# A change to a kernel

A Trainium2 kernel in Tile for eight cores. Each change is traced through the code before it is run; then its result is given, and at the end why.

## The inputs

From the reference program:

~~~python
kernel_name = 'mk_vit_tower_d1_tok_img768_r4_859951'
~~~

The reference program's inputs, by name, type and shape, before any split over the cores:

~~~text
x: bfloat16 [16, 3, 112, 112]
L0_tok_conv_w: bfloat16 [192, 3, 16, 16]
L0_tok_conv_b: bfloat16 [192]
L0_tok_pos_table: bfloat16 [1024, 192]
L0_attn_W_Q: bfloat16 [12, 192, 64]
L0_attn_b_Q: bfloat16 [12, 64]
L0_attn_W_K: bfloat16 [12, 192, 64]
L0_attn_b_K: bfloat16 [12, 64]
L0_attn_W_V: bfloat16 [12, 192, 64]
L0_attn_b_V: bfloat16 [12, 64]
L0_attn_W_O: bfloat16 [12, 64, 192]
L0_attn_b_O: bfloat16 [192]
L0_ffn_gate_w: bfloat16 [8, 192]
L0_ffn_w13: bfloat16 [8, 1024, 192]
L0_ffn_w2: bfloat16 [8, 192, 512]
L0_ffn_norm_w: bfloat16 [8, 192]
~~~

## The kernel

This version passes the check below.

~~~python
import numpy as np
import ml_dtypes
import concourse.bass as bass
from concourse import mybir
F32 = mybir.dt.float32
BF16 = mybir.dt.bfloat16
ALU = mybir.AluOpType
ACTF = mybir.ActivationFunctionType
AX = mybir.AxisListType
G8 = [list(range(8))]
NEG = -100000.0
CAP = 245.0
EPS_LN = 1e-5
EPS_RMS = 1e-6
C_MS, C_TRI, C_VAL = 0, 49, 177
C_N = 178
def input_shard_spec():
    r = ("core_a", "core_b", "hbm")
    return {
        "x": (r, None, None, None),
        "L0_ffn_w13": (r, None, None),
        "L0_ffn_w2": (r, None, None),
        "L0_ffn_norm_w": (r, None),
    }
def _consts():
    c = np.zeros((128, C_N), np.float32)
    valid = np.zeros(128, bool)
    order = np.full(128, -1)
    for b in range(2):
        for t in range(49):
            valid[64 * b + t] = True
            order[64 * b + t] = 49 * b + t
    for b in range(2):
        for a in range(64):
            for k in range(49):
                c[64 * b + a, C_MS + k] = 0.0 if (k <= a or a >= 49) else NEG
    for t1 in range(128):
        for t in range(128):
            if valid[t1] and valid[t] and order[t1] < order[t]:
                c[t1, C_TRI + t] = 1.0
    c[:, C_VAL] = valid
    return c.astype(ml_dtypes.bfloat16)
def _sel():
    c = np.zeros((7, 7, 128), np.float32)
    for jj, j in enumerate([0, 2, 4, 6, 1, 3, 5]):
        for i in range(7):
            for b in range(2):
                c[jj, i, 64 * b + 7 * i + j] = 1.0
    return c.reshape(7, -1).astype(ml_dtypes.bfloat16)
def kernel(tc, ins, outs):
    nc = tc.nc
    out = outs[0]
    cst_d = nc.inline_tensor(_consts(), name="kconsts")
    id_d = nc.inline_tensor(np.eye(128, dtype=np.float32).astype(ml_dtypes.bfloat16), name="kident")
    sel_d = nc.inline_tensor(_sel(), name="ksel")
    rt = np.zeros((8, 8), np.float32)
    for p in range(8):
        rt[p, :p] = 1.0
    rank_d = nc.inline_tensor(rt, name="krank")
    ET = mybir.EngineType
    with tc.tile_pool(name="sb", bufs=1) as sb, tc.tile_pool(
        name="ps", bufs=1, space=bass.MemoryType.PSUM
    ) as ps, tc.manual_schedule(engines={ET.PE, ET.DVE, ET.Activation, ET.SP}):
        def bank(i, shape, dt, name):
            return ps.tile(shape, dt, name=name, tag="b%d" % i)
        X = sb.tile([84, 8, 7, 16], BF16, name="X")
        X2 = sb.tile([84, 7, 8, 16], BF16, name="X2")
        cwn = sb.tile([96, 2, 768], BF16, name="cwn")
        identt = sb.tile([128, 128], BF16, name="identt")
        selt = sb.tile([7, 7, 128], BF16, name="selt")
        cst = sb.tile([128, C_N], BF16, name="cst")
        w13n = sb.tile([128, 8, 192], BF16, name="w13n")
        w2n = sb.tile([96, 2, 512], BF16, name="w2n")
        nwn = sb.tile([1, 192], BF16, name="nwn")
        posn = sb.tile([7, 7, 192], BF16, name="posn")
        cbn = sb.tile([1, 192], BF16, name="cbn")
        wq = [sb.tile([97, 2, 768], BF16, name="wq%d" % i) for i in range(3)]
        wo = sb.tile([128, 6, 192], BF16, name="wo")
        bo = sb.tile([1, 192], BF16, name="bo")
        gwn = sb.tile([8, 192], BF16, name="gwn")
        rankrow = sb.tile([1, 8], F32, name="rankrow")
        def load_w(eng, i, c):
            W = ins["L0_attn_W_" + "QKV"[i]]
            eng.dma_start(
                out=wq[i][0:96, c, :].rearrange("p (h m) -> p h m", h=12),
                in_=W[:, 96 * c:96 * c + 96, :].rearrange("h d m -> d h m"),
            )
        def load_b(eng, i):
            eng.dma_start(
                out=wq[i][96:97, 1, :],
                in_=ins["L0_attn_b_" + "QKV"[i]][:, :].rearrange("(o h) m -> o (h m)", o=1),
            )
        nc.sync.dma_start(
            out=X[:].rearrange("p a b c -> p (a b c)"),
            in_=ins["x"][:, :, :, :].rearrange("b c (i y) w -> (b c i) (y w)", i=14),
        )
        nc.sync.dma_start(out=identt[:], in_=id_d[:, :])
        pv = ins["L0_tok_pos_table"][:, :]
        for jp, (j0, nj) in enumerate(((0, 4), (4, 3))):
            for ip, (i0, ni) in enumerate(((0, 4), (1, 3))):
                src = bass.AP(
                    tensor=pv.tensor,
                    offset=pv.offset + (ip * 4 * 32 + jp * 4) * 192,
                    ap=[[9 * 192, nj], [9 * 32 * 192, ni], [1, 192]],
                )
                (nc.sync, nc.gpsimd)[jp].dma_start(out=posn[j0:j0 + nj, i0:7:2, :], in_=src)
        nc.scalar.dma_start(
            out=cwn[:],
            in_=ins["L0_tok_conv_w"][:, :, :, :].rearrange("(c p) i a b -> p c (i a b)", c=2),
        )
        nc.scalar.dma_start(out=selt[:].rearrange("a b c -> a (b c)"), in_=sel_d[:, :])
        nc.scalar.dma_start(out=cbn[:], in_=ins["L0_tok_conv_b"][:].unsqueeze(0))
        nc.scalar.dma_start(
            out=w13n[:], in_=ins["L0_ffn_w13"][0, :, :].rearrange("(p c) d -> p c d", c=8)
        )
        load_w(nc.scalar, 0, 0)
        load_w(nc.scalar, 0, 1)
        nc.sync.dma_start(out=nwn[:], in_=ins["L0_ffn_norm_w"][:, :])
        load_w(nc.sync, 1, 0)
        load_w(nc.sync, 1, 1)
        load_b(nc.gpsimd, 0)
        load_b(nc.gpsimd, 1)
        nc.gpsimd.dma_start(out=cst[:], in_=cst_d[:, :])
        load_b(nc.gpsimd, 2)
        nc.gpsimd.dma_start(out=gwn[:], in_=ins["L0_ffn_gate_w"][:, :])
        nc.gpsimd.dma_start(out=bo[:], in_=ins["L0_attn_b_O"][:].unsqueeze(0))
        nc.sync.dma_start(
            out=w2n[:], in_=ins["L0_ffn_w2"][0, :, :].rearrange("(c p) h -> p c h", p=96)
        )
        load_w(nc.sync, 2, 0)
        load_w(nc.sync, 2, 1)
        nc.sync.dma_start(
            out=wo[:],
            in_=ins["L0_attn_W_O"][:, :, :].rearrange("(p two) m d -> (two m) p d", two=2),
        )
        pid = nc.sync.partition_id()
        nc.sync.dma_start(out=rankrow[:], in_=rank_d[bass.ds(pid, 1), :])
        nc.scalar.preload_act_table(ACTF.Exp)
        ident = identt[:]
        ones = sb.tile([128, 128], BF16, name="ones")
        onesf = sb.tile([1, 128], F32, name="onesf")
        mhalf = sb.tile([128, 1], F32, name="mhalf")
        phalf = sb.tile([128, 1], F32, name="phalf")
        pT = sb.tile([128, 6, 128], BF16, name="pT")
        xTh = sb.tile([97, 2, 113], BF16, name="xTh")
        xTl = sb.tile([96, 2, 113], BF16, name="xTl")
        identf = sb.tile([128, 128], F32, name="identf")
        identc = identf[:].rearrange("p (b t) -> p b t", b=2)[:, :, 0:49]
        diag = sb.tile([128, 2, 49], F32, name="diag")
        hc = sb.tile([128, 192], F32, name="hc")
        zTf = sb.tile([96, 2, 128], F32, name="zTf")
        zTh = sb.tile([128, 6, 128], BF16, name="zTh")
        zTl = sb.tile([128, 6, 128], BF16, name="zTl")
        Pf = sb.tile([128, 12, 64], F32, name="Pf")
        V = sb.tile([128, 2, 6, 64], F32, name="V")
        act = [sb.tile([128, 4, 128], BF16, name="act%d" % i) for i in range(2)]
        nc.vector.memset(ones[:], 1.0)
        nc.vector.memset(pT[:], 0.0)
        nc.vector.memset(xTh[:], 0.0)
        nc.vector.memset(xTl[:], 0.0)
        nc.vector.memset(xTh[96:97, :, :], 1.0)
        nc.vector.memset(onesf[:], 1.0)
        nc.vector.memset(mhalf[:], -0.5)
        nc.vector.memset(phalf[:], 0.5)
        nc.gpsimd.memset(Pf[:], 0.0)
        nc.gpsimd.memset(zTh[:], 0.0)
        nc.gpsimd.memset(zTl[:], 0.0)
        nc.gpsimd.memset(zTf[:], 0.0)
        for a in act:
            nc.gpsimd.memset(a[:], 0.0)
        ndum = [0]
        def warm(bk, n, cols=512):
            t = bank(bk, [128, 512], F32, "dm%d" % ndum[0])
            ndum[0] += 1
            for _ in range(n):
                nc.tensor.matmul(
                    t[:, 0:cols], ones[:], ones[:, 0:1].to_broadcast([128, cols]),
                    start=True, stop=True,
                    skip_group_check=True,
                )
        warm(7, 7)
        Xv = X[:].rearrange("p y j x -> p j y x")
        nc.vector.tensor_copy(X2[:], Xv)
        nc.vector.tensor_copy(identf[:], ident)
        xp = bank(2, [128, 7, 84], BF16, "xp")
        for j in range(7):
            nc.tensor.transpose(
                xp[:, j, :], X2[:, j, :, :].rearrange("p y x -> p (y x)"), ident[0:84, 0:84]
            )
        wTs = sb.tile([128, 6, 192], BF16, name="wTs")
        ct = [bank(0, [128, 3, 192], BF16, "cwT0"), bank(1, [128, 3, 192], BF16, "cwT1")]
        for kk in range(6):
            for c in range(2):
                nc.tensor.transpose(
                    ct[kk // 3][:, kk % 3, 96 * c:96 * c + 96],
                    cwn[:, c, 128 * kk:128 * kk + 128],
                    ident[0:96, 0:96],
                )
        for hf in range(2):
            for b in range(2):
                src = xp[:].rearrange("p j (b c i h) -> p b h c i j", b=2, c=3, h=2)[:, b, hf]
                dst = pT[:].rearrange("p (c h) t -> p c h t", h=2)[:, :, hf, 64 * b:64 * b + 49]
                dst = dst.rearrange("p c (i j) -> p c i j", j=7)
                if b == 0:
                    nc.vector.tensor_copy(dst, src)
                else:
                    nc.scalar.copy(dst, src)
        nc.vector.tensor_copy(wTs[:, 0:3, :], ct[0][:])
        nc.scalar.copy(wTs[:, 3:6, :], ct[1][:])
        nws = sb.tile([96, 2], F32, name="nws")
        mine13 = sb.tile([96, 2, 1024], BF16, name="mine13")
        mine2 = sb.tile([128, 4, 192], BF16, name="mine2")
        every13 = sb.tile([96, 8, 2, 1024], BF16, name="every13")
        every2 = sb.tile([128, 8, 4, 192], BF16, name="every2")
        nwp = bank(7, [96, 2], F32, "nwp")
        for c in range(2):
            nc.tensor.matmul(
                nwp[:, c:c + 1], nwn[0:1, 96 * c:96 * c + 96], ones[0:1, 0:1], start=True, stop=True
            )
        w13T = [bank(5 + c, [96, 8, 128], BF16, "w13T%d" % c) for c in range(2)]
        def tr13(c):
            for k in range(8):
                nc.tensor.transpose(w13T[c][:, k, :], w13n[:, k, 96 * c:96 * c + 96], ident)
        def evac13(c):
            src = w13T[c][:].rearrange("p k (g q) -> p g k q", g=2)
            dst = mine13[:, c, :].rearrange("p (g k q) -> p g k q", g=2, k=8)
            return dst, src
        nc.vector.tensor_copy(nws[:], nwp[:])
        warm(7, 2)
        tr13(0)
        tr13(1)
        hp = bank(3, [128, 192], F32, "hp")
        nc.tensor.matmul(hp[:], ones[0:1, :], cbn[:], start=True, stop=False)
        for i in range(7):
            nc.tensor.matmul(hp[:], selt[:, i, :], posn[:, i, :], start=False, stop=False)
        for k in range(6):
            nc.tensor.matmul(hp[:], pT[:, k, :], wTs[:, k, :], start=False, stop=(k == 5))
        for c in range(2):
            d13, s13 = evac13(c)
            nc.scalar.mul(d13, s13, nws[:, c:c + 1])
        h = sb.tile([128, 192], F32, name="h")
        st = sb.tile([128, 6], F32, name="st")
        mv = sb.tile([128, 2], F32, name="mv")
        rstd = sb.tile([128, 1], F32, name="rstd")
        nc.vector.bn_stats(st[:], hp[:])
        nc.vector.bn_aggr(mv[:], st[:])
        nc.vector.tensor_scalar_add(rstd[:], mv[:, 1:2], EPS_LN)
        nc.gpsimd.tensor_tensor(rstd[:], rstd[:], mhalf[:], ALU.pow)
        nc.vector.tensor_scalar(hc[:], hp[:], mv[:, 0:1], None, ALU.subtract)
        nc.vector.tensor_scalar(diag[:], identc, rstd[:], None, ALU.mult)
        nc.scalar.copy(h[:], hp[:])
        warm(4, 3)
        t2 = bank(0, [128, 4, 192], BF16, "w2T")
        for k in range(4):
            for c2 in range(2):
                for c in range(2):
                    nc.tensor.transpose(
                        t2[64 * c2:64 * c2 + 64, k, 96 * c:96 * c + 96],
                        w2n[:, c, 2 * k + c2:512:8], ident[0:96, 0:96],
                    )
        warm(4, 3)
        xTp = bank(7, [96, 2, 98], F32, "xTp")
        for c in range(2):
            nc.tensor.matmul(
                xTp[:, c, :], hc[:, 96 * c:96 * c + 96],
                diag[:].rearrange("p b t -> p (b t)"), start=True, stop=True,
            )
        warm(4, 1)
        nc.scalar.copy(xTh[0:96, :, 0:98], xTp[:])
        nc.scalar.copy(mine2[:], t2[:])
        nc.vector.tensor_tensor(xTl[:, :, 0:98], xTp[:], xTh[0:96, :, 0:98], ALU.subtract)
        xparts = ((xTh, 0, 96), (xTh, 1, 97), (xTl, 0, 96), (xTl, 1, 96))
        qT = sb.tile([128, 6, 98], F32, name="qT")
        kT = sb.tile([128, 6, 98], F32, name="kT")
        for which, dst, banks in ((0, qT, (1, 5)), (1, kT, (2, 4))):
            ts = [bank(banks[half], [128, 3, 98], F32, "qk%d%d" % (which, half)) for half in range(2)]
            for g in range(2):
                for half in range(2):
                    for p3 in range(3):
                        p = 3 * half + p3
                        for i in (2 * g, 2 * g + 1):
                            xs, c, K = xparts[i]
                            nc.tensor.matmul(
                                ts[half][:, p3, :], wq[which][0:K, c, 128 * p:128 * p + 128],
                                xs[0:K, c, 0:98],
                                start=(i == 0 and p3 == 0), stop=(i == 3), skip_group_check=True,
                            )
            d0, d1 = dst[:, 0:3, :], dst[:, 3:6, :]
            if which == 0:
                nc.vector.tensor_scalar_mul(d0, ts[0][:], 0.125)
                nc.scalar.mul(d1, ts[1][:], 0.125)
            else:
                nc.vector.tensor_copy(d0, ts[0][:])
                nc.scalar.copy(d1, ts[1][:])
        maskS = cst[:, C_MS:C_MS + 49].unsqueeze(1).to_broadcast([128, 6, 49])
        negm = sb.tile([128, 2, 6], BF16, name="negm")
        ssum = sb.tile([128, 6, 2], F32, name="ssum")
        rsum = sb.tile([128, 12], F32, name="rsum")
        sc = [bank(3, [128, 6, 49], F32, "sc0"), bank(7, [128, 6, 49], F32, "sc1")]
        for r in range(2):
            nc.tensor.matmul(sc[r][:], ident, maskS, start=True, stop=False, skip_group_check=True)
        warm(6, 1)
        for p in range(6):
            for r in range(2):
                for b in range(2):
                    nc.tensor.matmul(
                        sc[r][64 * b:64 * b + 49, p, :],
                        qT[64 * r:64 * r + 64, p, 49 * b:49 * b + 49],
                        kT[64 * r:64 * r + 64, p, 49 * b:49 * b + 49],
                        start=False, stop=True, skip_group_check=True,
                    )
        for r in range(2):
            nc.vector.tensor_reduce(negm[:, r, :], sc[r][:], axis=AX.X, op=ALU.max, negate=True)
        vb = [bank(b, [128, 6, 64], F32, "v%d" % b) for b in range(2)]
        wv = [wq[2][:, c, :].rearrange("k (p r m) -> k p r m", p=6, r=2) for c in range(2)]
        def vmm(b, i):
            xs, c, K = xparts[i]
            for r in range(2):
                nc.tensor.matmul(
                    vb[b][64 * r:64 * r + 64, :, :], xs[0:K, c, 49 * b:49 * b + 64],
                    wv[c][0:K, :, r, :], start=(i == 0), stop=(i == 3), skip_group_check=True,
                )
        Pv = Pf[:].rearrange("q (p r) k -> q p r k", r=2)
        def fold(r):
            nc.tensor.matmul(
                sc[r][:], ident, negm[:, r, :].unsqueeze(2).to_broadcast([128, 6, 49]),
                start=False, stop=True, skip_group_check=True,
            )
        vmm(0, 0)
        vmm(0, 1)
        fold(0)
        nc.scalar.activation(Pv[:, :, 0, 0:49], sc[0][:], ACTF.Exp)
        vmm(0, 2)
        fold(1)
        nc.scalar.activation(Pv[:, :, 1, 0:49], sc[1][:], ACTF.Exp)
        vmm(0, 3)
        nc.scalar.copy(V[:, 0], vb[0][:])
        for i in range(4):
            vmm(1, i)
        nc.scalar.copy(V[:, 1], vb[1][:])
        nc.vector.tensor_reduce(ssum[:, :, 0], Pv[:, :, 0, 0:49], axis=AX.X, op=ALU.add)
        nc.vector.tensor_reduce(ssum[:, :, 1], Pv[:, :, 1, 0:49], axis=AX.X, op=ALU.add)
        nc.vector.reciprocal(rsum[:], ssum[:].rearrange("q p r -> q (p r)"))
        PTp = [bank(2, [128, 3, 128], F32, "PTp0"), bank(4, [128, 3, 128], F32, "PTp1")]
        PT = sb.tile([128, 6, 2, 49], F32, name="PT")
        for j in range(3):
            nc.vector.tensor_tensor(
                Pf[:, 4 * j:4 * j + 4, 0:49], Pf[:, 4 * j:4 * j + 4, 0:49],
                rsum[:, 4 * j:4 * j + 4].unsqueeze(2).to_broadcast([128, 4, 49]), ALU.mult,
            )
            for p in (2 * j, 2 * j + 1):
                nc.tensor.transpose(
                    PTp[p // 3][:, p % 3, :],
                    Pf[:, 2 * p:2 * p + 2, :].rearrange("q a k -> q (a k)"), identf[:],
                )
        for hf, cp in ((0, nc.scalar.copy), (1, nc.vector.tensor_copy)):
            cp(
                PT[:, 3 * hf:3 * hf + 3],
                PTp[hf][:].rearrange("k p (b t) -> k p b t", b=2)[:, :, :, 0:49],
            )
        gwp = bank(3, [96, 2, 8], BF16, "gwp")
        gwT = sb.tile([96, 2, 8], F32, name="gwT")
        for c in range(2):
            nc.tensor.transpose(gwp[:, c, :], gwn[:, 96 * c:96 * c + 96], ident[0:8, 0:8])
        warm(6, 1)
        with tc.collective(
            replica_groups=G8, shared_outs=[every13[:], every2[:]], sems=2, stream="w"
        ) as cc:
            cc.remote_dma_broadcast_einops(
                every13[:].rearrange("p r c h -> p r (c h)"),
                mine13[:].rearrange("p c h -> p (c h)"),
                remote_sem=cc.sems[0], repeat="R p f -> S p R f",
            )
            cc.remote_dma_broadcast_einops(
                every2[:].rearrange("p r c h -> p r (c h)"),
                mine2[:].rearrange("p c h -> p (c h)"),
                remote_sem=cc.sems[1], repeat="R p f -> S p R f",
            )
            cc.wait_inc(cc.sems[0], 16, acquire=[every13[:]])
            cc.wait_inc(cc.sems[1], 16, acquire=[every2[:]])
        zp = [bank((6, 5)[hf], [128, 3, 2, 49], F32, "zp%d" % hf) for hf in range(2)]
        def zmm(r, p, b, first):
            nc.tensor.matmul(
                zp[p // 3][64 * r:64 * r + 64, p % 3, b, :],
                V[64 * r:64 * r + 49, b, p, :], PT[64 * r:64 * r + 49, p, b, :],
                start=first, stop=True, skip_group_check=True,
            )
        for step in range(2):
            for p3 in range(3):
                for b in range(2):
                    for r in range(2):
                        zmm(r, 3 * (r ^ step) + p3, b, p3 == 0 and b == 0)
            if step == 0:
                at = bank(0, [128, 192], F32, "at")
                nc.tensor.matmul(
                    at[:, 0:64], ones[:], ones[:, 0:64], start=True, stop=False,
                    skip_group_check=True,
                )
        nc.tensor.matmul(
            at[:], ones[0:1, :], bo[:], start=True, stop=False, skip_group_check=True
        )
        nc.tensor.matmul(
            at[:], identf[:], h[:], start=False, stop=False, skip_group_check=True
        )
        nc.vector.tensor_copy(gwT[:], gwp[:])
        for hf in range(2):
            zh = zTh[:, 3 * hf:3 * hf + 3, :].rearrange("m p (b t) -> m p b t", b=2)[:, :, :, 0:49]
            zl = zTl[:, 3 * hf:3 * hf + 3, :].rearrange("m p (b t) -> m p b t", b=2)[:, :, :, 0:49]
            nc.scalar.copy(zh, zp[hf][:])
            nc.vector.tensor_tensor(zl, zp[hf][:], zh, ALU.subtract)
        for hf, zz in ((0, zTh), (1, zTh), (0, zTl), (1, zTl)):
            for p in range(3 * hf, 3 * hf + 3):
                nc.tensor.matmul(
                    at[:], zz[:, p, :], wo[:, p, :], start=False,
                    stop=(zz is zTl and p == 5), skip_group_check=True,
                )
        nc.scalar.preload_act_table(ACTF.Silu)
        warm(2, 7)
        h2 = sb.tile([128, 192], F32, name="h2")
        st2 = sb.tile([128, 6], F32, name="st2")
        mv2 = sb.tile([128, 2], F32, name="mv2")
        va = sb.tile([128, 1], F32, name="va")
        s2 = sb.tile([128, 1], F32, name="s2")
        ve2 = sb.tile([128, 1], F32, name="ve2")
        rve = sb.tile([128, 1], F32, name="rve")
        q2 = sb.tile([128, 1], F32, name="q2")
        invr = sb.tile([128, 1], F32, name="invr")
        zTb = sb.tile([96, 2, 98], BF16, name="zTb")
        nc.vector.bn_stats(st2[:], at[:])
        nc.vector.bn_aggr(mv2[:], st2[:])
        nc.vector.tensor_scalar(
            va[:], mv2[:, 1:2], 1.0 + EPS_RMS / 4, EPS_RMS / 4 * EPS_LN, ALU.mult, ALU.add
        )
        nc.gpsimd.tensor_tensor(s2[:], va[:], mhalf[:], ALU.pow)
        hc2 = sb.tile([128, 192], F32, name="hc2")
        diag2 = sb.tile([128, 2, 49], F32, name="diag2")
        nc.vector.tensor_scalar(hc2[:], at[:], mv2[:, 0:1], None, ALU.subtract)
        nc.vector.tensor_scalar(diag2[:], identc, s2[:], None, ALU.mult)
        nc.scalar.copy(h2[:], at[:])
        nc.vector.tensor_scalar_add(ve2[:], mv2[:, 1:2], EPS_LN)
        nc.vector.reciprocal(rve[:], ve2[:])
        nc.vector.tensor_mul(q2[:], va[:], rve[:])
        nc.gpsimd.tensor_tensor(invr[:], q2[:], phalf[:], ALU.pow)
        z2p = bank(1, [96, 2, 98], F32, "z2p")
        for c in range(2):
            nc.tensor.matmul(
                z2p[:, c, :], hc2[:, 96 * c:96 * c + 96],
                diag2[:].rearrange("p b t -> p (b t)"), start=True, stop=True,
            )
        warm(2, 1)
        nc.vector.tensor_copy(zTb[:], z2p[:])
        nc.scalar.copy(
            zTf[:].rearrange("p c (b t) -> p c b t", b=2)[:, :, :, 0:49],
            z2p[:].rearrange("p c (b t) -> p c b t", b=2),
        )
        lg = bank(7, [128, 8], F32, "lg")
        l = sb.tile([128, 8], F32, name="l")
        mx = sb.tile([128, 8], F32, name="mx")
        sel = sb.tile([128, 8], BF16, name="sel")
        cnt = sb.tile([1, 8], F32, name="cnt")
        cnts = sb.tile([1, 8, 8], F32, name="cnts")
        nb = sb.tile([128, 1], F32, name="nb")
        th = sb.tile([128, 8], F32, name="th")
        wgt = sb.tile([128, 8], F32, name="wgt")
        oc = sb.tile([1, 8, 8], F32, name="oc")
        offs = sb.tile([1, 8], F32, name="offs")
        cw = sb.tile([128, 8], F32, name="cw")
        cs = sb.tile([128, 1], F32, name="cs")
        cz = sb.tile([128, 1], F32, name="cz")
        acc = sb.tile([128, 192], F32, name="acc")
        fin = sb.tile([128, 192], BF16, name="fin")
        sgs = [sb.tile([128, 4, 98], BF16, name="sg%d" % i) for i in range(2)]
        g, u, y = {}, {}, {}
        def gmm(e):
            g[e] = bank((2, 3)[e % 2], [128, 4, 98], F32, "g%d" % e)
            gu(e, g[e], 0)
        def umm(e):
            u[e] = bank((4, 5)[e % 2], [128, 4, 98], F32, "u%d" % e)
            gu(e, u[e], 512)
        def gu(e, dst, h0):
            for k in range(4):
                for c in range(2):
                    nc.tensor.matmul(
                        dst[:, k, :], every13[:, e, c, h0 + 128 * k:h0 + 128 * k + 128],
                        zTb[:, c, :], start=(c == 0), stop=(c == 1),
                    )
        def ymm(e):
            y[e] = bank((6, 0, 1)[e % 3], [128, 192], F32, "y%d" % e)
            for k in range(4):
                nc.tensor.matmul(
                    y[e][:], act[e % 2][:, k, :], every2[:, e, k, :], start=(k == 0), stop=(k == 3)
                )
        def silu(e):
            nc.scalar.activation(sgs[e % 2][:], g[e][:], ACTF.Silu)
        def mul(e):
            nc.vector.tensor_mul(
                act[e % 2][:].rearrange("p k (b t) -> p k b t", b=2)[:, :, :, 0:49],
                sgs[e % 2][:].rearrange("p k (b t) -> p k b t", b=2),
                u[e][:].rearrange("p k (b t) -> p k b t", b=2),
            )
        def comb(e):
            nc.vector.scalar_tensor_tensor(
                (fin if e == 7 else acc)[:], y[e][:], cw[:, e:e + 1], acc[:], ALU.mult, ALU.add
            )
        gmm(0)
        for c in range(2):
            nc.tensor.matmul(lg[:], zTf[:, c, :], gwT[:, c, :], start=(c == 0), stop=(c == 1))
        silu(0)
        umm(0)
        nc.vector.max(mx[:], lg[:])
        nc.vector.tensor_scalar(sel[:], lg[:], mx[:, 1:2], None, ALU.is_ge)
        cntp = bank(6, [1, 8], F32, "cntp")
        nc.tensor.matmul(cntp[:], cst[:, C_VAL:C_VAL + 1], sel[:], start=True, stop=True)
        nc.vector.tensor_copy(cnt[:], cntp[:])
        with tc.collective(replica_groups=G8, shared_outs=[cnts[:]], sems=1, stream="c") as cc:
            cc.remote_dma_broadcast_einops(
                cnts[:], cnt[:], remote_sem=cc.sems[0], repeat="R p f -> S p R f"
            )
            cc.wait_inc(cc.sems[0], 16, acquire=[cnts[:]])
        mul(0)
        gmm(1)
        silu(1)
        umm(1)
        nc.vector.tensor_scalar_mul(l[:], lg[:], invr[:])
        nc.vector.tensor_scalar(nb[:], mx[:, 0:1], mx[:, 1:2], -0.5, ALU.add, ALU.mult)
        nc.vector.tensor_mul(nb[:], nb[:], invr[:])
        nc.scalar.activation(th[:], l[:], ACTF.Tanh, bias=nb[:])
        ymm(0)
        mul(1)
        gmm(2)
        silu(2)
        umm(2)
        nc.vector.tensor_scalar(wgt[:], th[:], 0.5, 0.5, ALU.mult, ALU.add)
        nc.vector.tensor_mul(wgt[:], wgt[:], sel[:])
        ymm(1)
        mul(2)
        nc.vector.tensor_mul(oc[:], cnts[:], rankrow[:].unsqueeze(2).to_broadcast([1, 8, 8]))
        nc.vector.tensor_reduce(
            offs[:], oc[:].rearrange("p r e -> p e r"), axis=AX.X, op=ALU.add
        )
        gmm(3)
        silu(3)
        umm(3)
        posp = bank(7, [128, 8], F32, "posp")
        nc.tensor.matmul(posp[:], cst[:, C_TRI:C_TRI + 128], sel[:], start=True, stop=False)
        nc.tensor.matmul(posp[:], onesf[:], offs[:], start=False, stop=True)
        ymm(2)
        mul(3)
        nc.vector.scalar_tensor_tensor(
            cw[:], posp[:], CAP - 0.5, wgt[:], ALU.is_lt, ALU.mult
        )
        nc.vector.reduce_sum(cs[:], cw[:], axis=AX.X)
        nc.vector.scalar_tensor_tensor(cz[:], cs[:], invr[:], s2[:], ALU.mult, ALU.mult)
        nc.vector.scalar_tensor_tensor(acc[:], hc2[:], cz[:], h2[:], ALU.mult, ALU.add)
        comb(0)
        gmm(4)
        silu(4)
        umm(4)
        ymm(3)
        mul(4)
        comb(1)
        comb(2)
        for e in range(5, 8):
            gmm(e)
            silu(e)
            umm(e)
            ymm(e - 1)
            mul(e)
            comb(e - 2)
        ymm(7)
        comb(6)
        comb(7)
        fall = sb.tile([128, 8, 192], BF16, name="fall")
        with tc.collective(replica_groups=G8, shared_outs=[fall[:]], sems=1, stream="f") as cc:
            cc.remote_dma_broadcast_einops(
                fall[:], fin[:], remote_sem=cc.sems[0], repeat="R p f -> S p R f"
            )
            cc.wait_inc(cc.sems[0], 16, acquire=[fall[:]])
        ov = out[:, :, :].rearrange("(r b) t d -> b t r d", b=2)
        nc.sync.dma_start(out=ov[0], in_=fall[0:49, :, :])
        nc.scalar.dma_start(out=ov[1], in_=fall[64:113, :, :])
~~~

## The check

Each version is built for the chip and then run in the instruction-level simulator with its race detector on. The run must end, and the outputs must be finite and agree with the reference within bounds. A version can fail by a data race, a semaphore race, a deadlock, NaN or inf, wrong values, a read of memory that it has not written, or a refusal by the build. The simulator fills memory that was never written with NaN and refuses most reads of bytes that still belong to an earlier tile. Tile gives a tile its slot at its first write; tiles of one tag take their slots in the order in which the code first writes them, while other ready work may be reordered; a deadlock over slots is found when the kernel is built. The race detector takes semaphore waits and drains, with what follows from them, as order. Queue order serves between TensorE's matmuls and transposes, except in the row-tile case below; on another engine it does not order a compute instruction's write after an earlier compute instruction's read, whatever the distance. It also counts as data races, when nothing orders them, two engines on one PSUM bank and 32-partition quadrant, reads included; two matmuls from different row tiles of one tiling mode into one bank and quadrant; and two Pool instructions in which different Q7 cores both read or both write the same 16 partitions, the cores being counted from each operand's start partition. A wait on an engine's compute instruction covers its earlier compute instructions. Most reads of SBUF or PSUM bytes last written under another tensor's name are refused, padding included.

## Change 1, to the kernel above

~~~diff
--- before.py
+++ after.py
@@ -108,14 +108,15 @@
             out=cwn[:],
             in_=ins["L0_tok_conv_w"][:, :, :, :].rearrange("(c p) i a b -> p c (i a b)", c=2),
         )
+        nc.scalar.preload_act_table(ACTF.Exp)
         nc.scalar.dma_start(out=selt[:].rearrange("a b c -> a (b c)"), in_=sel_d[:, :])
         nc.scalar.dma_start(out=cbn[:], in_=ins["L0_tok_conv_b"][:].unsqueeze(0))
-        nc.scalar.dma_start(
+        nc.sync.dma_start(out=nwn[:], in_=ins["L0_ffn_norm_w"][:, :])
+        nc.sync.dma_start(
             out=w13n[:], in_=ins["L0_ffn_w13"][0, :, :].rearrange("(p c) d -> p c d", c=8)
         )
-        load_w(nc.scalar, 0, 0)
-        load_w(nc.scalar, 0, 1)
-        nc.sync.dma_start(out=nwn[:], in_=ins["L0_ffn_norm_w"][:, :])
+        load_w(nc.sync, 0, 0)
+        load_w(nc.sync, 0, 1)
         load_w(nc.sync, 1, 0)
         load_w(nc.sync, 1, 1)
         load_b(nc.gpsimd, 0)
@@ -135,13 +136,12 @@
         )
         pid = nc.sync.partition_id()
         nc.sync.dma_start(out=rankrow[:], in_=rank_d[bass.ds(pid, 1), :])
-        nc.scalar.preload_act_table(ACTF.Exp)
         ident = identt[:]
         ones = sb.tile([128, 128], BF16, name="ones")
         onesf = sb.tile([1, 128], F32, name="onesf")
         mhalf = sb.tile([128, 1], F32, name="mhalf")
         phalf = sb.tile([128, 1], F32, name="phalf")
-        pT = sb.tile([128, 6, 128], BF16, name="pT")
+        pT = [sb.tile([128, 3, 128], BF16, name="pT%d" % i) for i in range(2)]
         xTh = sb.tile([97, 2, 113], BF16, name="xTh")
         xTl = sb.tile([96, 2, 113], BF16, name="xTl")
         identf = sb.tile([128, 128], F32, name="identf")
@@ -155,7 +155,8 @@
         V = sb.tile([128, 2, 6, 64], F32, name="V")
         act = [sb.tile([128, 4, 128], BF16, name="act%d" % i) for i in range(2)]
         nc.vector.memset(ones[:], 1.0)
-        nc.vector.memset(pT[:], 0.0)
+        for t in pT:
+            nc.vector.memset(t[:], 0.0)
         nc.vector.memset(xTh[:], 0.0)
         nc.vector.memset(xTl[:], 0.0)
         nc.vector.memset(xTh[96:97, :, :], 1.0)
@@ -196,15 +197,11 @@
                     cwn[:, c, 128 * kk:128 * kk + 128],
                     ident[0:96, 0:96],
                 )
-        for hf in range(2):
+        for hf, cp in ((0, nc.vector.tensor_copy), (1, nc.scalar.copy)):
             for b in range(2):
                 src = xp[:].rearrange("p j (b c i h) -> p b h c i j", b=2, c=3, h=2)[:, b, hf]
-                dst = pT[:].rearrange("p (c h) t -> p c h t", h=2)[:, :, hf, 64 * b:64 * b + 49]
-                dst = dst.rearrange("p c (i j) -> p c i j", j=7)
-                if b == 0:
-                    nc.vector.tensor_copy(dst, src)
-                else:
-                    nc.scalar.copy(dst, src)
+                dst = pT[hf][:, :, 64 * b:64 * b + 49].rearrange("p c (i j) -> p c i j", j=7)
+                cp(dst, src)
         nc.vector.tensor_copy(wTs[:, 0:3, :], ct[0][:])
         nc.scalar.copy(wTs[:, 3:6, :], ct[1][:])
         nws = sb.tile([96, 2], F32, name="nws")
@@ -234,7 +231,9 @@
         for i in range(7):
             nc.tensor.matmul(hp[:], selt[:, i, :], posn[:, i, :], start=False, stop=False)
         for k in range(6):
-            nc.tensor.matmul(hp[:], pT[:, k, :], wTs[:, k, :], start=False, stop=(k == 5))
+            nc.tensor.matmul(
+                hp[:], pT[k % 2][:, k // 2, :], wTs[:, k, :], start=False, stop=(k == 5)
+            )
         for c in range(2):
             d13, s13 = evac13(c)
             nc.scalar.mul(d13, s13, nws[:, c:c + 1])
@@ -250,14 +249,6 @@
         nc.vector.tensor_scalar(diag[:], identc, rstd[:], None, ALU.mult)
         nc.scalar.copy(h[:], hp[:])
         warm(4, 3)
-        t2 = bank(0, [128, 4, 192], BF16, "w2T")
-        for k in range(4):
-            for c2 in range(2):
-                for c in range(2):
-                    nc.tensor.transpose(
-                        t2[64 * c2:64 * c2 + 64, k, 96 * c:96 * c + 96],
-                        w2n[:, c, 2 * k + c2:512:8], ident[0:96, 0:96],
-                    )
         warm(4, 3)
         xTp = bank(7, [96, 2, 98], F32, "xTp")
         for c in range(2):
@@ -267,12 +258,11 @@
             )
         warm(4, 1)
         nc.scalar.copy(xTh[0:96, :, 0:98], xTp[:])
-        nc.scalar.copy(mine2[:], t2[:])
         nc.vector.tensor_tensor(xTl[:, :, 0:98], xTp[:], xTh[0:96, :, 0:98], ALU.subtract)
         xparts = ((xTh, 0, 96), (xTh, 1, 97), (xTl, 0, 96), (xTl, 1, 96))
         qT = sb.tile([128, 6, 98], F32, name="qT")
         kT = sb.tile([128, 6, 98], F32, name="kT")
-        for which, dst, banks in ((0, qT, (1, 5)), (1, kT, (2, 4))):
+        for which, dst, banks in ((0, qT, (0, 1)), (1, kT, (2, 4))):
             ts = [bank(banks[half], [128, 3, 98], F32, "qk%d%d" % (which, half)) for half in range(2)]
             for g in range(2):
                 for half in range(2):
@@ -338,6 +328,14 @@
         for i in range(4):
             vmm(1, i)
         nc.scalar.copy(V[:, 1], vb[1][:])
+        t2 = bank(5, [128, 4, 192], BF16, "w2T")
+        for k in range(4):
+            for c2 in range(2):
+                for c in range(2):
+                    nc.tensor.transpose(
+                        t2[64 * c2:64 * c2 + 64, k, 96 * c:96 * c + 96],
+                        w2n[:, c, 2 * k + c2:512:8], ident[0:96, 0:96],
+                    )
         nc.vector.tensor_reduce(ssum[:, :, 0], Pv[:, :, 0, 0:49], axis=AX.X, op=ALU.add)
         nc.vector.tensor_reduce(ssum[:, :, 1], Pv[:, :, 1, 0:49], axis=AX.X, op=ALU.add)
         nc.vector.reciprocal(rsum[:], ssum[:].rearrange("q p r -> q (p r)"))
@@ -378,6 +376,7 @@
             )
             cc.wait_inc(cc.sems[0], 16, acquire=[every13[:]])
             cc.wait_inc(cc.sems[1], 16, acquire=[every2[:]])
+        nc.scalar.copy(mine2[:], t2[:])
         zp = [bank((6, 5)[hf], [128, 3, 2, 49], F32, "zp%d" % hf) for hf in range(2)]
         def zmm(r, p, b, first):
             nc.tensor.matmul(
~~~

### Trace

1. The diff, hunk by hunk.
 - `preload_act_table(ACTF.Exp)` moves up the Activation queue. The loads of `w13n` and `wq[0]` move from `nc.scalar` to `nc.sync`, and `nwn` is loaded just before `w13n`.
 - `pT` [128, 6, 128] becomes two tiles [128, 3, 128], `pT0` and `pT1`, each memset by VectorE.
 - The patch evacuation is split by `hf` rather than by `b`. The `hp` matmuls index `pT[k % 2][:, k // 2, :]`.
 - The `t2` transposes leave bank 0 and the LN phase. They come after `copy(V[:, 1], ...)` and use bank 5.
 - The `qT` banks go from (1, 5) to (0, 1).
 - `nc.scalar.copy(mine2[:], t2[:])` moves from before the `xTl` subtraction to after the first `tc.collective` block.

2. DMA moves. `load_w(nc.sync, 0, 0)` writes `wq[0][0:96, 0, :]`, whose first reader is the `qk00` matmul. `nwn` is read by the `nwp` matmuls and `w13n` by `tr13`. Each load is still written in the code above its reader, under the same tile name, so Tile's read-after-write tracking places the semaphore wait. These transfers neither cast nor transpose in the crossbar, and Sync is an HWDGE issuer, so they are legal there.

3. Activation table. Does preloading Exp earlier change a result? The functions on Activation before the real Exp are copies and `mul`. The Trainium skill's page on ScalarE says that cheap functions such as copy and identity are in every set. A preload names no buffer. Nothing is lost here.

4. The `pT` split.
 - The old destination was `pT` viewed as `(c h)`, slice `[:, :, hf]`, so slot k = 2c + hf.
 - The new one is `pT[hf][:, c, ...]`. For k = 0 the matmul reads `pT[0][:, 0]` (c=0, h=0), for k = 3 it reads `pT[1][:, 1]` (c=1, h=1), and for k = 5 it reads `pT[1][:, 2]` (c=2, h=1). All agree with 2c + h.
 - Shapes: `dst` is [128, 3, 49] split to [128, 3, 7, 7]. `src` after `[:, b, hf]` is p, c, i, j = [128-partition view of `xp`, 3, 7, 7], which is the form used before.
 - Columns 49–63 and 113–127 of both tiles hold zeros from `for t in pT: nc.vector.memset(t[:], 0.0)`. The ScalarE copies into `pT[1]` follow a VectorE memset of the same tile, which is a tracked dependency.
 - `xp` in bank 2 is read by VectorE for hf=0 and by ScalarE for hf=1. Could the two reads collide? Both name one tile, and Tile serializes any same-bank pair of two engines within a tensor, so they are ordered.

5. Banks 0 and 1 in first-write order.
 - Bank 0: `cwT0`, `qk00`, `v0`, `at`, and later `y` tiles. `qk00` must wait for `tensor_copy(wTs[:, 0:3, :], ct[0][:])`, far earlier. `v0` waits for `tensor_scalar_mul(d0, ts[0][:], 0.125)`, which the score matmuls needed already.
 - Bank 1: `cwT1`, `qk01`, `v1`, `z2p`. `v1` waits for `nc.scalar.mul(d1, ts[1][:], 0.125)`, again earlier in program order. No cycle appears.

6. Bank 5: `w13T0`, `w2T`, `zp1`, then the odd `u` tiles.
 - `w13T0` is released by `nc.scalar.mul(d13, s13, nws[:, c:c + 1])` with c = 0, which precedes the new position.
 - `t2` holds 4·192·2 = 1536 bytes, inside one 2048-byte bank. Its outputs start at partitions 0 and 64, with 64 columns, as before.
 - `zp1` first gets written in `zmm` with r = 1 at step 0 (3·(1^0) = 3, so p//3 = 1). It must wait for the last reader of `t2`, which is now `nc.scalar.copy(mine2[:], t2[:])`. That copy comes before `zmm` in the code, so the wait goes backwards in program order.

7. `mine2`. Which lines write it, and which read it?
 - Writer: the only one in the version after the change is `nc.scalar.copy(mine2[:], t2[:])`. No memset covers it. The Pool memsets are of `Pf`, `zTh`, `zTl`, `zTf` and `act`.
 - Reader: `cc.remote_dma_broadcast_einops(every2[:]..., mine2[:]..., remote_sem=cc.sems[1], ...)`.
 - The reader stands inside the `with tc.collective` block. The writer stands on the line after that block.
 - Before the change the copy was next to the `xTh` copy, hundreds of instructions ahead of the broadcast.

8. Could Tile order the copy before the broadcast all the same? Dependencies are tracked from the access history as instructions are traced. At the broadcast the history of `mine2` holds no write, so no read-after-write wait can come from it. The later copy then becomes a write after a read: it waits for the broadcast's source read, not the other way round. The broadcast therefore sources 128 × 4 × 192 bf16 elements that nothing has written.

9. Could bytes of an older tile or another writer make the source valid? `sb` has `bufs=1` and `mine2` has its own name as tag, so no earlier tile of that tag fills the slot. The `mine13` half is sound: `nc.scalar.mul(d13, s13, ...)` precedes the broadcast for both c. Only `mine2` is exposed. The slot of `mine2` would come with its first write, and the broadcast precedes that, so the read is of memory without a written value on any schedule.

10. Could this surface as another class first? If the simulator let the values through, they would be NaN in `every2`, reaching `ymm(0)`. A hang would need the copy to be waited on by the broadcast, and no line makes that wait. A data race on `mine2` is unlikely, since the write-after-read is tracked. A stop in the builder for a tile read without a writer is conceivable, but the printed lines do not show such a check.

11. Remaining read: `wv` and `xTh[..., 49*b:49*b+64]` are unchanged, with columns 98–112 zeroed by the memset. `PTp` in banks 2 and 4 and `gwp` in bank 3 are untouched.

12. Weighing. The `pT` split, the bank rotation and the queue moves all close. The moved copy leaves the broadcast of `mine2` with no writer ahead of it, on every schedule and on all eight cores. The forecast is a failure by a read of memory that was never written, with NaN or a build refusal as the less likely guises.

Verdict before the run: it reads memory that it has not written, or goes out of bounds (chance of passing: 3 in 100).

### Result

The version read memory that it had not written, or went out of bounds.

~~~text
concourse.bass_interp.WorkerFailure: Worker process crashed during simulation: 1 (exit code 1), 2 (exit code 1), 3 (exit code 1), 5 (exit code 1), 7 (exit code 1)
Worker 1 raised RuntimeError: Attempt to read data for sbuf tensor mine2_223 (id: 45) accessed memory that's uninitialized
(The other workers' errors are in this exception's `raised`, and on stderr.)
~~~

## Trying a fix

Steps 7 and 8 found this fault. The message's `mine2_223` is the tile `mine2`, read by worker 1's `every2` broadcast before the copy from `t2`. A repair must put that copy ahead of the `every2` broadcast; directly before the collective block keeps the late `w2T` work.

~~~diff
--- before.py
+++ after.py
@@ -362,4 +362,5 @@
             nc.tensor.transpose(gwp[:, c, :], gwn[:, 96 * c:96 * c + 96], ident[0:8, 0:8])
         warm(6, 1)
+        nc.scalar.copy(mine2[:], t2[:])
         with tc.collective(
             replica_groups=G8, shared_outs=[every13[:], every2[:]], sems=2, stream="w"
@@ -377,5 +378,4 @@
             cc.wait_inc(cc.sems[0], 16, acquire=[every13[:]])
             cc.wait_inc(cc.sems[1], 16, acquire=[every2[:]])
-        nc.scalar.copy(mine2[:], t2[:])
         zp = [bank((6, 5)[hf], [128, 3, 2, 49], F32, "zp%d" % hf) for hf in range(2)]
         def zmm(r, p, b, first):
~~~

The copy writes all of `mine2`, from a `t2` whose 16 transposes fill all 4 x 192 columns on 128 partitions, and the broadcast now waits for it. Bank 5 keeps the order `w13T0`, `w2T`, `zp1`, with each reader written before the next tile's first write, so no cycle forms. The remaining risk is a fault in the bank moves or the `pT` split that the early stop hid; both look closed, so a pass is likely. Chance of passing: 91 in 100.

The patched version passed the check.

The run confirms that `nc.scalar.copy(mine2[:], t2[:])` before the block suffices, with the bank moves and the `pT` split kept; the patched version was not run on a chip. The patch cures the fault. It gives up only the copy's place after the block, so the `mine2` send waits for a copy it truly needs. Directly after the `t2` transposes, ahead of the `PT` copies, would be another place (not run).

## Why change 1 failed

Tile derives a dependency from the accesses traced so far, so a send waits only for writes of its source that the code issues above it. The rule comes from Tile's access tracking. Before the change the copy stood in the LN phase, well above the block, and that protected the send.

On a chip the send would push whatever SBUF held to all cores as expert weights, which `ymm` multiplies: wrong outputs (not run).

The trace in hindsight. The forecast was right. Step 7 decided it, and steps 8 and 9 closed the ways out.

Some details are false, and none touches the verdict. Step 6 gives the `t2` transposes outputs of "64 columns"; each output is 64 partitions by 96 columns. Step 7 puts the old copy "hundreds of instructions ahead of the broadcast"; the code issues about 120 between them.

Step 11 calls columns 98–112 of `xTh` zeroed; that holds for rows 0–95 only, since `nc.vector.memset(xTh[96:97, :, :], 1.0)` leaves 1.0 in row 96. Step 5's list for bank 1 also leaves out the later `y2` and `y5`.

The result settles step 10's doubt: the simulator stopped at the read itself, before NaN spread, and the build raised no objection. The pass of the patched version bears out step 12, where the `pT` split, the bank rotation and the queue moves were judged sound.

To carry over. When a change moves a write of a tile under Tile, check that the write still stands in the code above every read that needs it, the source read of a broadcast included, because a write issued later in the code is ordered after that read.
